# A change to a kernel

A Trainium2 kernel in raw Bass. Each change is traced through the code before it is run; then its result is given, and at the end why.

## The inputs

The reference program's inputs, by name, type and shape:

~~~text
x: float32 [8, 112, 256]
ctx_1024: float32 [8, 375, 256]
mask_SxS2_ik0: int32 [112, 375]
L0_attn_w_qkv: float32 [256, 768]
L0_attn_b_qkv: float32 [768]
L0_attn_w_out: float32 [256, 256]
L0_attn_b_out: float32 [256]
L0_xattn_Wq: float32 [256, 256]
L0_xattn_Wk: float32 [256, 256]
L0_xattn_Wv: float32 [256, 256]
L0_ffn_W1: float32 [1024, 256]
L0_ffn_b1: float32 [1024]
L0_ffn_W2: float32 [256, 1024]
L0_ffn_b2: float32 [256]
~~~

## The kernel

This version passes the check below. Parts that the changes do not touch are left out, as marked.

~~~python
from contextlib import ExitStack
import concourse.bass as bass
from concourse import mybir
ALU = mybir.AluOpType
ACT = mybir.ActivationFunctionType
AX = mybir.AxisListType
F32 = mybir.dt.float32
F32R = mybir.dt.float32r
BF16 = mybir.dt.bfloat16
I32 = mybir.dt.int32
B, S, D = 8, 112, 256
T = B * S
P = 128
KD = D // P
NH, DH = 16, 16
S2 = 375
CC, CP = 3, 125
F = 1024
FB = F // P
TC = 512
HALVES = 2
HB = B // HALVES
HT = HB * S
NG, GH = 4, 4
QUAD = 32
MAGIC = 0x5F3759DF
STRIDE, WINDOW = 32, 64
EPS = 1e-5
BIG = -1.0e30
PARTS = 3
QK = 6 * DH
QKM = QK + 2
Q_RUNS = [(0, 0, 3), (3, 0, 2), (5, 0, 1)]
K_RUNS = [(b, p, 1) for b, p in enumerate((0, 0, 0, 1, 1, 2))]
def build(nc, x, ctx_rows, ctx_cols, mask, w_qkv, b_qk, b_v, w_out, b_out, wq, wk, wv_t,
          w1_t, b1, w2_t, b2, eye, eye_b, k_ones, band, band_t, out):
    with ExitStack() as stack:
        def sb(name, shape, dt=F32, where=stack):
            return where.enter_context(nc.sbuf_tensor(name, shape, dt))
        def bank(name):
            return stack.enter_context(nc.psum_tensor(name, [P, 512], F32))
        def sem(name):
            return stack.enter_context(nc.semaphore(name))
# ... lines 44 to 48 left out
        bqk_s = sb("bqk_s", [P, 4])
        bv_s = sb("bv_s", [S, D])
        bout_s = sb("bout_s", [S, D])
        b1_s = sb("b1_s", [P, FB])
        b2_s = sb("b2_s", [S, D])
        eye_s = sb("eye_s", [P, P])
        eyeb_s = sb("eyeb_s", [P, P], BF16)
        band_s = sb("band_s", [S, S], BF16)
        bandt_s = sb("bandt_s", [S, S], BF16)
        ones_s = sb("ones_s", [P, P])
        mask_i = sb("mask_i", [S, S2], I32)
        mask_s = sb("mask_s", [S, S2])
        x_s = sb("x_s", [S, B, D])
        x1_s = sb("x1_s", [S, B, D])
        xn_s = sb("xn_s", [S, B, D])
# ... lines 64 to 67 left out
        tmp = sb("tmp", [S, 2, B])
        v_s = sb("v_s", [S, B, NH, DH + 1])
        nmax = sb("nmax", [S, NH])
        shift = sb("shift", [NH, 2, S], BF16)
        pt_s = sb("pt_s", [S, 2, GH, S])
        ov_s = sb("ov_s", [P, NG, S])
        rec_s = sb("rec_s", [S, NH])
        o_s = sb("o_s", [S, D])
        ot_s = sb("ot_s", [P, KD, S])
        xr_s = sb("xr_s", [S, D])
        xt_s = sb("xt_s", [P, KD, S])
        tt_s = sb("tt_s", [P, KD, S])
        sc_s = sb("sc_s", [S, S2])
        p2_s = sb("p2_s", [S, S2])
        red_s = sb("red_s", [S, 2])
        rec2_s = sb("rec2_s", [S, 2])
        p2t_s = sb("p2t_s", [CP, CC, S])
        y_s = sb("y_s", [S, D])
        yt_s = sb("yt_s", [P, KD, S])
        w1_s = sb("w1_s", [P, KD, F])
        w2_s = sb("w2_s", [P, FB, D])
        w1_r = sb("w1_r", [P, KD, F], F32R)
        w2_r = sb("w2_r", [P, FB, D], F32R)
        wsum = sb("wsum", [P, 2, 2])
        thr = sb("thr", [P, 2, 3])
        low_s = sb("low_s", [P, 2, TC])
        with ExitStack() as first:
            wqkv_s = sb("wqkv_s", [P, KD, 3 * D], F32, first)
            xn_t = sb("xn_t", [P, KD, T], F32, first)
            part_s = sb("part_s", [P, 2, PARTS, HT], BF16, first)
            rest_s = sb("rest_s", [P, 2, HT], F32, first)
        ctx_r = sb("ctx_r", [CP, B * CC, D])
        with ExitStack() as early:
            q_st = sb("q_st", [QKM, NH, T], BF16, early)
            k_st = sb("k_st", [QKM, NH, T], BF16, early)
            ctx_t = sb("ctx_t", [P, KD, B * S2], F32, early)
        xh_t = sb("xh_t", [P, KD, T], F32R)
        xl_t = sb("xl_t", [P, KD, T], F32R)
        h_s = sb("h_s", [P, 2, HT])
        hh_s = sb("hh_s", [P, FB, T], F32R)
        hl_s = sb("hl_s", [P, FB, T], F32R)
        parts_d = nc.dram_tensor("parts_d", (2, PARTS, P, 2, T), BF16, kind="Internal").ap()
        banks = [bank(f"bank{i}") for i in range(8)]
        def sems(names):
            return [sem(n) for n in names.split()]
        ld_eye, ld_x0, ld_x1, ld_qk, ld_v, ld_c, ld_wx, ld_ctx = sems(
            "ld_eye ld_x0 ld_x1 ld_qk ld_v ld_c ld_wx ld_ctx")
        ld_x = [ld_x0, ld_x1]
        ld_w = sems("ld_w1 ld_w2")
        ones_ok, vones_ok, kones_ok, mask_ok, ovz_ok = sems("ones_ok vones_ok kones_ok mask_ok ovz_ok")
        st_ok, mv_ok, var_ok, root_ok, xn_ok = sems("st_ok mv_ok var_ok root_ok xn_ok")
        xnp_ok, xnt_ok, qkp_ok, p1_ok, r1_ok, p2_ok, p3_ok, vp_ok, v_ok, xb_ok = sems(
            "xnp_ok xnt_ok qkp_ok p1_ok r1_ok p2_ok p3_ok vp_ok v_ok xb_ok")
        pw_ok = sems("pw_ok0 pw_ok1")
        qk_ld = sems("qk_ld0 qk_ld1")
        wa_p, wa_ok, ws_ok, wsp_ok, thr_sum, thr_ok, low_ok, tern_ok = sems(
            "wa_p wa_ok ws_ok wsp_ok thr_sum thr_ok low_ok tern_ok")
        s_ok, max_ok, mt_ok, sh_ok, sl_ok, shift_ld = sems("s_ok max_ok mt_ok sh_ok sl_ok shift_ld")
        st_p, exp_ok, pv_ok, ov_ok, op_ok, rec_ok, o_ok, otp_ok, ot_ok, ao_ok, x1_ok = sems(
            "st_p exp_ok pv_ok ov_ok op_ok rec_ok o_ok otp_ok ot_ok ao_ok x1_ok")
        xr_ok, xtp_ok, xt_ok, ttp_ok, tt_ok, s2_ok, sc_ok, nm2_ok, e2_ok, r2_ok = sems(
            "xr_ok xtp_ok xt_ok ttp_ok tt_ok s2_ok sc_ok nm2_ok e2_ok r2_ok")
        ptp_ok, pt_ok, yp_ok, y_ok, ytp_ok, yt_ok, co_ok, x2_ok = sems(
            "ptp_ok pt_ok yp_ok y_ok ytp_ok yt_ok co_ok x2_ok")
        x3p_ok, x3h_ok, x3l_ok, hp_ok, h_ok, hh_ok, hl_ok, f_ok, y2_ok, xb2_ok, st_out = sems(
            "x3p_ok x3h_ok x3l_ok hp_ok h_ok hh_ok hl_ok f_ok y2_ok xb2_ok st_out")
        def after(eng, signal, count):
            if count > 0:
                eng.wait_ge(signal, count)
        V0, OV, OP, SMALL, AO = 4, 4, 5, 6, 7
        XT, TT, SC, PT, YY, YT, CO = 0, 1, 2, 3, 4, 5, 6
        HID = (2, 7)
        OUT = (3, 4, 5, 6)
        block = stack.enter_context(nc.Block())
        @block.sync
        def _(sp):
            for h in range(HALVES):
                sp.dma_start(x_s[:, HB * h:HB * h + HB, :],
                             x[HB * h:HB * h + HB].rearrange("b s d -> s b d")).then_inc(ld_x[h], 16)
                if h == 0:
                    sp.dma_start(wqkv_s[:, :, 0:2 * D],
                                 w_qkv[:, 0:2 * D].rearrange("(k p) e -> p k e", p=P)).then_inc(ld_qk, 16)
                    sp.dma_start(bqk_s[:], b_qk).then_inc(ld_qk, 16)
            sp.dma_start(wqkv_s[:, :, 2 * D:3 * D],
                         w_qkv[:, 2 * D:3 * D].rearrange("(k p) e -> p k e", p=P)).then_inc(ld_v, 16)
            sp.dma_start(bv_s[:], b_v.partition_broadcast(S)).then_inc(ld_v, 16)
            for w, src in ((wq_s, wq), (wk_s, wk), (wvt_s, wv_t), (wout_s, w_out)):
                sp.dma_start(w[:], src.rearrange("(k p) e -> p k e", p=P)).then_inc(ld_wx, 16)
            for h in range(HALVES):
                for m in range(4):
                    n = 4 * h + m
                    sp.wait_ge(p3_ok, n + 1)
                    sp.dma_start(parts_d[m // 2, :, :, m % 2, HT * h:HT * h + HT].rearrange("c p t -> p c t"),
                                 part_s[:, n % 2]).then_inc(pw_ok[n % 2], 16)
                    if m % 2:
                        side = m // 2
                        for p in range(2):
                            sp.wait_ge(pw_ok[p], 16 * (2 * h + side + 1))
                        dst, runs = ((q_st, Q_RUNS), (k_st, K_RUNS))[side]
                        for row, part, count in runs:
                            sp.dma_start(
                                dst[DH * row:DH * (row + count), :, HT * h:HT * h + HT],
                                parts_d[side, part:part + count, :, :, HT * h:HT * h + HT].rearrange(
                                    "c (d g) k t -> (c d) (g k) t", d=DH)).then_inc(qk_ld[h], 16)
            for b in range(B):
                sp.wait_ge(sl_ok, b + 1)
                for r in range(2):
                    sp.dma_start(q_st[QK + r:QK + r + 1, :, S * b:S * b + S],
                                 shift[:, r, :]).then_inc(shift_ld, 16)
            for b in range(B):
                sp.wait_ge(y2_ok, b + 1)
                sp.dma_start(out[b], x_s[:, b, :]).then_inc(st_out, 16)
            sp.wait_ge(st_out, 16 * B)
        @block.gpsimd
        def _(pool):
            pool.dma_start(eye_s[:], eye).then_inc(ld_eye, 16)
            for dst, src in ((eyeb_s, eye_b), (band_s, band), (bandt_s, band_t), (mask_i, mask),
                             (bout_s, b_out.partition_broadcast(S)), (b2_s, b2.partition_broadcast(S)), (b1_s, b1)):
                pool.dma_start(dst[:], src).then_inc(ld_c, 16)
            pool.memset(ones_s[:], 1.0).then_inc(ones_ok, 1)
            pool.memset(v_s[:, :, :, DH:DH + 1], 1.0).then_inc(vones_ok, 1)
            pool.dma_start(k_st[QK:QKM].rearrange("p h t -> p (h t)"), k_ones).then_inc(kones_ok, 16)
            pool.wait_ge(qk_ld[0], 16 * (len(Q_RUNS) + len(K_RUNS)))
            pool.dma_start(w1_s[:], w1_t.rearrange("(k p) f -> p k f", p=P)).then_inc(ld_w[0], 16)
            pool.wait_ge(qk_ld[1], 16 * (len(Q_RUNS) + len(K_RUNS)))
            pool.dma_start(w2_s[:], w2_t.rearrange("(k p) d -> p k d", p=P)).then_inc(ld_w[1], 16)
            for k in range(KD):
                pool.dma_start(ctx_t[:, k, :], ctx_cols[P * k:P * k + P, :]).then_inc(ld_ctx, 16)
            pool.wait_ge(qkp_ok, 8)
            pool.wait_ge(vp_ok, B)
            for p in range(2):
                pool.wait_ge(pw_ok[p], 16 * 4)
            pool.wait_ge(p3_ok, 8)
            for h in range(HALVES):
                n = B * CC // HALVES
                pool.dma_start(ctx_r[:, n * h:n * h + n, :],
                               ctx_rows.rearrange("(c p) d -> p c d", p=CP)[:, n * h:n * h + n, :]).then_inc(ld_ctx, 16)
            pool.wait_ge(ld_c, 16 * 7)
            pool.wait_ge(xn_ok, B)
            for b in range(B):
                pool.tensor_tensor(x_s[:, b, :], x_s[:, b, :], bout_s[:], ALU.add).then_inc(xb_ok, 1)
            pool.wait_ge(thr_ok, 4)
            for i, (w, t) in enumerate(((w1_s, w1_r), (w2_s, w2_r))):
                wf = w[:].rearrange("p a b -> p (a b)")
                tf = t[:].rearrange("p a b -> p (a b)")
                for c in range(KD * F // TC):
                    n = KD * F // TC * i + c
                    sl = slice(TC * c, TC * c + TC)
                    after(pool, tern_ok, n - 1)
                    pool.tensor_scalar(low_s[:, c % 2, :], wf[:, sl], thr[:, i, 2:3], None, ALU.is_lt).then_inc(low_ok, 1)
                    pool.tensor_scalar(wf[:, sl], wf[:, sl], thr[:, i, 1:2], None, ALU.is_gt).then_inc(low_ok, 1)
                    pool.wait_ge(low_ok, 2 * n + 2)
                    pool.tensor_tensor(tf[:, sl], wf[:, sl], low_s[:, c % 2, :], ALU.subtract).then_inc(tern_ok, 1)
            for b in range(B):
                pool.wait_ge(x2_ok, b + 1)
                pool.tensor_tensor(x_s[:, b, :], x1_s[:, b, :], b2_s[:], ALU.add).then_inc(xb2_ok, 1)
        @block.scalar
        def _(act):
            def wide(n):
                return banks[n][:, 0:KD * S].rearrange("p (k s) -> p k s", k=KD)
            act.wait_ge(ld_qk, 32)
            for h in range(HALVES):
                for k in range(KD):
                    act.wait_ge(xnp_ok, KD * h + k + 1)
                    act.copy(xn_t[:, k, HT * h:HT * h + HT], banks[k][:, 0:HT]).then_inc(xnt_ok, 1)
                for m in range(4):
                    n = 4 * h + m
                    act.wait_ge(qkp_ok, n + 1)
                    after(act, pw_ok[n % 2], 16 * (n // 2))
                    act.activation(part_s[:, n % 2, 0, :], banks[2 + n % 2][:, 0:HT], ACT.Identity,
                                   bias=bqk_s[:, m:m + 1]).then_inc(p1_ok, 1)
                    act.wait_ge(r1_ok, n + 1)
                    act.copy(part_s[:, n % 2, 1, :], rest_s[:, n % 2, :]).then_inc(p2_ok, 1)
            for k in range(KD):
                act.wait_ge(wa_p, k + 1)
                act.copy(wa_s[:, k, :], banks[6 + k][:, 0:D]).then_inc(wa_ok, 1)
            def shift_high(b):
                act.wait_ge(mt_ok, b + 1)
                after(act, shift_ld, 32 * b)
                act.copy(shift[:, 0, :], banks[SMALL][0:NH, 0:S]).then_inc(sh_ok, 1)
            def values_out(b):
                act.wait_ge(pv_ok, NG * b + NG)
                after(act, op_ok, b)
                act.copy(ov_s[:], banks[OV][:, 0:NG * S].rearrange("p (g s) -> p g s", g=NG)).then_inc(ov_ok, 1)
            def probs(b, g):
                n = NG * b + g
                act.wait_ge(st_p, n + 1)
                after(act, pv_ok, n - 1)
                act.activation(pt_s[:, g % 2, :, :],
                               banks[2 + g % 2][0:S, 0:GH * S].rearrange("p (h s) -> p h s", h=GH),
                               ACT.Exp, scale=DH ** -0.5).then_inc(exp_ok, 1)
            def heads_out(b):
                act.wait_ge(otp_ok, b + 1)
                after(act, ao_ok, b)
                act.copy(ot_s[:], wide(SMALL)).then_inc(ot_ok, 1)
            def a_slot(b):
                if 0 <= b - 1 < B:
                    shift_high(b - 1)
                if 0 <= b - 3 < B:
                    values_out(b - 3)
                if 0 <= b - 2 < B:
                    probs(b - 2, 0)
                    probs(b - 2, 1)
                if 0 <= b - 3 < B:
                    heads_out(b - 3)
                if 0 <= b - 2 < B:
                    probs(b - 2, 2)
                    probs(b - 2, 3)
            def norm_out(b):
                act.wait_ge(xtp_ok, b + 1)
                after(act, ttp_ok, b)
                act.copy(xt_s[:], wide(XT)).then_inc(xt_ok, 1)
            def query_out(b):
                act.wait_ge(ttp_ok, b + 1)
                after(act, s2_ok, b)
                act.copy(tt_s[:], wide(TT)).then_inc(tt_ok, 1)
            def x_slot(b):
                if 0 <= b - 1 < B:
                    act.wait_ge(ptp_ok, b)
                    after(act, yp_ok, b - 1)
                    act.copy(p2t_s[:], banks[PT][0:CP, 0:CC * S].rearrange("p (c s) -> p c s", c=CC)).then_inc(pt_ok, 1)
                if b + 1 < B:
                    norm_out(b + 1)
# ... lines 291 to 304 left out
                if 0 <= b - 1 < B:
                    act.wait_ge(ytp_ok, b)
                    after(act, co_ok, b - 1)
                    act.copy(yt_s[:], wide(YT)).then_inc(yt_ok, 1)
            def ffn_in(h):
                for k in range(KD):
                    act.wait_ge(x3p_ok, KD * h + k + 1)
                    act.copy(xh_t[:, k, HT * h:HT * h + HT], banks[k][:, 0:HT]).then_inc(x3h_ok, 1)
            def ffn_hidden(h, f):
                n = FB * h + f
                act.wait_ge(hp_ok, n + 1)
                after(act, hl_ok, n - 1)
                act.activation(h_s[:, n % 2, :], banks[HID[n % 2]][:, 0:HT], ACT.Gelu,
                               bias=b1_s[:, f:f + 1]).then_inc(h_ok, 1)
            for b in range(B + 1):
                a_slot(b)
# ... lines 321 to 324 left out
            for b in range(B + 1):
                if b == B:
                    ffn_in(0)
                x_slot(b)
            act.wait_ge(ld_c, 16 * 7)
            for f in range(FB):
                ffn_hidden(0, f)
# ... lines 332 to 335 left out
        def _(dve):
            def row_stats(n, b):
                dve.bn_stats(stats[:, n, b, :], (x_s if n == 0 else x1_s)[:, b, :]).then_inc(st_ok, 1)
            def inverse_root(n, h):
                cols = slice(HB * h, HB * h + HB)
                call = HALVES * n + h
                dve.wait_ge(st_ok, HB * (call + 1))
                for b in range(HB * h, HB * h + HB):
                    dve.bn_aggr(mv[:, n, b, :], stats[:, n, b, :]).then_inc(mv_ok, 1)
                dve.wait_ge(mv_ok, HB * (call + 1))
                v = var[:, n, cols]
                dve.tensor_scalar(v, mv[:, n, cols, 1], EPS, None, ALU.add).then_inc(var_ok, 1)
                dve.wait_ge(var_ok, call + 1)
                dve.tensor_scalar(root[:, n, 0, cols].bitcast(I32), v.bitcast(I32), -0.5, float(MAGIC),
                                  ALU.mult, ALU.add).then_inc(root_ok, 1)
                for i in range(3):
                    y, done = root[:, n, i, cols], 10 * call + 3 * i
                    dve.wait_ge(root_ok, done + 1)
                    dve.tensor_tensor(tmp[:, 0, cols], y, y, ALU.mult).then_inc(root_ok, 1)
                    dve.wait_ge(root_ok, done + 2)
                    dve.scalar_tensor_tensor(tmp[:, 1, cols], tmp[:, 0, cols], -0.5, v,
                                             ALU.mult, ALU.mult).then_inc(root_ok, 1)
                    dve.wait_ge(root_ok, done + 3)
                    dve.scalar_tensor_tensor(root[:, n, i + 1, cols], tmp[:, 1, cols], 1.5, y,
                                             ALU.add, ALU.mult).then_inc(root_ok, 1)
                dve.wait_ge(root_ok, 10 * (call + 1))
            def normalize(dst, n, b, signal):
                dve.tensor_scalar(dst, (x_s if n == 0 else x1_s)[:, b, :], mv[:, n, b, 0:1], root[:, n, 3, b:b + 1],
                                  ALU.subtract, ALU.mult).then_inc(signal, 1)
            for h in range(HALVES):
                dve.wait_ge(ld_x[h], 16)
                for b in range(HB * h, HB * h + HB):
                    row_stats(0, b)
                inverse_root(0, h)
                for b in range(HB * h, HB * h + HB):
                    normalize(xn_s[:, b, :], 0, b, xn_ok)
            for n in range(8):
                dve.wait_ge(p1_ok, n + 1)
                dve.scalar_tensor_tensor(rest_s[:, n % 2, :], banks[2 + n % 2][:, 0:HT], bqk_s[:, n % 4:n % 4 + 1],
                                         part_s[:, n % 2, 0, :], ALU.add, ALU.subtract).then_inc(r1_ok, 1)
                dve.wait_ge(p2_ok, n + 1)
                dve.tensor_tensor(part_s[:, n % 2, 2, :], rest_s[:, n % 2, :], part_s[:, n % 2, 1, :],
                                  ALU.subtract).then_inc(p3_ok, 1)
            dve.wait_ge(ld_v, 32)
            for b in range(B):
                dve.wait_ge(vp_ok, b + 1)
                dve.tensor_tensor(v_s[:, b, :, 0:DH], banks[V0 + b % 2][0:S, 0:D].rearrange("p (h d) -> p h d", h=NH),
                                  bv_s[:].rearrange("p (h d) -> p h d", h=NH), ALU.add).then_inc(v_ok, 1)
            dve.wait_ge(v_ok, B)
            dve.memset(banks[OV][:, 0:NG * S], 0.0).then_inc(ovz_ok, 1)
            dve.wait_ge(ld_c, 16 * 7)
            dve.tensor_scalar(mask_s[:], mask_i[:], 0.0, BIG, ALU.is_equal, ALU.mult).then_inc(mask_ok, 1)
            def weight_sum(i, k):
                dve.wait_ge(ld_w[i], 16)
                w = (w1_s, w2_s)[i]
                dve.tensor_reduce(wsum[:, i, k:k + 1], w[:].rearrange("p a b -> p (a b)")[:, F * k:F * k + F],
                                  AX.X, ALU.add, apply_absolute_value=True).then_inc(ws_ok, 1)
            def thresholds():
                dve.wait_ge(wsp_ok, 1)
                for i in range(2):
                    dve.tensor_reduce(thr[:, i, 0:1], banks[AO][:, 2 * i:2 * i + 2], AX.X, ALU.add).then_inc(thr_sum, 1)
                    dve.wait_ge(thr_sum, 2 * i + 1)
                    dve.tensor_scalar(thr[:, i, 0:1], thr[:, i, 0:1], 1.0 / (F * D), 1e-8,
                                      ALU.mult, ALU.max).then_inc(thr_sum, 1)
                    dve.wait_ge(thr_sum, 2 * i + 2)
                    for j, c in ((1, 0.5), (2, -0.5)):
                        dve.tensor_scalar(thr[:, i, j:j + 1], thr[:, i, 0:1], c, None, ALU.mult).then_inc(thr_ok, 1)
            def shift_low(b):
                dve.wait_ge(sh_ok, b + 1)
                dve.tensor_tensor(shift[:, 1, :], banks[SMALL][0:NH, 0:S], shift[:, 0, :], ALU.subtract).then_inc(sl_ok, 1)
            def row_max(b, g):
                dve.wait_ge(s_ok, NG * b + g + 1)
                if g == 0:
                    after(dve, mt_ok, b)
                dve.tensor_reduce(nmax[:, GH * g:GH * g + GH],
                                  banks[g % 2][0:S, 0:GH * S].rearrange("p (h s) -> p h s", h=GH),
                                  AX.X, ALU.max, negate=True).then_inc(max_ok, 1)
            def divide(b):
                dve.wait_ge(op_ok, b + 1)
                after(dve, otp_ok, b)
                o = banks[OP][0:S, :].rearrange("p (h d) -> p h d", d=QUAD)
                dve.reciprocal(rec_s[:], o[:, :, DH]).then_inc(rec_ok, 1)
                dve.wait_ge(rec_ok, b + 1)
                dve.tensor_tensor(o_s[:].rearrange("p (h d) -> p h d", h=NH), o[:, :, 0:DH],
                                  rec_s[:].unsqueeze(2).to_broadcast([S, NH, DH]), ALU.mult).then_inc(o_ok, 1)
            def residual(b):
                dve.wait_ge(ao_ok, b + 1)
                dve.wait_ge(xb_ok, b + 1)
                dve.tensor_tensor(x1_s[:, b, :], banks[AO][0:S, 0:D], x_s[:, b, :], ALU.add).then_inc(x1_ok, 1)
                dve.wait_ge(x1_ok, b + 1)
                row_stats(1, b)
            def a_slot(b):
                if 0 <= b - 1 < B:
                    shift_low(b - 1)
                if b < B:
                    row_max(b, 0)
                if 0 <= b - 3 < B:
                    divide(b - 3)
                if b < B:
                    for g in range(1, NG):
                        row_max(b, g)
                if 0 <= b - 3 < B:
                    residual(b - 3)
            def norm_rows(b):
                after(dve, xtp_ok, b)
                normalize(xr_s[:], 1, b, xr_ok)
            def x_slot(b):
                if b < B:
                    dve.wait_ge(s2_ok, b + 1)
                    after(dve, e2_ok, b)
                    dve.scalar_tensor_tensor(sc_s[:], banks[SC][0:S, 0:S2], D ** -0.5, mask_s[:],
                                             ALU.mult, ALU.add).then_inc(sc_ok, 1)
                    dve.wait_ge(sc_ok, b + 1)
                    dve.tensor_reduce(red_s[:, 0:1], sc_s[:], AX.X, ALU.max, negate=True).then_inc(nm2_ok, 1)
                if b + 2 < B:
                    norm_rows(b + 2)
# ... lines 452 to 455 left out
                if 0 <= b - 2 < B:
                    dve.wait_ge(co_ok, b - 1)
                    dve.tensor_tensor(x1_s[:, b - 2, :], banks[CO][0:S, 0:D], x1_s[:, b - 2, :], ALU.add).then_inc(x2_ok, 1)
                    dve.wait_ge(x2_ok, b - 1)
                    row_stats(2, b - 2)
            def ffn_norm(h):
                inverse_root(2, h)
                for b in range(HB * h, HB * h + HB):
                    normalize(xn_s[:, b, :], 2, b, xn_ok)
            def ffn_in(h):
                for k in range(KD):
                    dve.wait_ge(x3h_ok, KD * h + k + 1)
                    dve.tensor_tensor(xl_t[:, k, HT * h:HT * h + HT], banks[k][:, 0:HT],
                                      xh_t[:, k, HT * h:HT * h + HT].bitcast(F32), ALU.subtract).then_inc(x3l_ok, 1)
            def ffn_hidden(h, f):
                n = FB * h + f
                toks = slice(HT * h, HT * h + HT)
                dve.wait_ge(h_ok, n + 1)
                dve.tensor_copy(hh_s[:, f, toks], h_s[:, n % 2, :]).then_inc(hh_ok, 1)
                dve.wait_ge(hh_ok, n + 1)
                dve.tensor_tensor(hl_s[:, f, toks], h_s[:, n % 2, :], hh_s[:, f, toks].bitcast(F32),
                                  ALU.subtract).then_inc(hl_ok, 1)
            def ffn_out(b):
                dve.wait_ge(f_ok, b + 1)
                dve.wait_ge(xb2_ok, b + 1)
                dve.tensor_tensor(x_s[:, b, :], banks[OUT[b % 4]][0:S, 0:D], x_s[:, b, :], ALU.add).then_inc(y2_ok, 1)
            for b in range(B):
                a_slot(b)
# ... lines 484 to 496 left out
            for b in range(B + 2):
                if b == HB + 2:
                    dve.wait_ge(xnp_ok, 4)
                    ffn_norm(0)
                x_slot(b)
# ... lines 502 to 507 left out
            for f in range(FB):
                ffn_hidden(1, f)
                if f % 2:
                    ffn_out(f // 2)
            for b in range(HB, B):
                ffn_out(b)
        @block.tensor
        def _(pe):
            def rows_to_columns(h, first, signal):
                for k in range(KD):
                    for i in range(HB):
                        pe.wait_ge(xn_ok, first + HB * h + i + 1)
                        mm = pe.transpose(banks[k][:, S * i:S * i + S],
                                          xn_s[:, HB * h + i, P * k:P * k + P], eye_s[0:S, 0:S])
                    mm.then_inc(signal, 1)
            def split_over_k(out, lhs, rhs):
                for k in range(KD):
                    mm = pe.matmul(out, lhs(k), rhs(k), start=(k == 0), stop=(k == KD - 1))
                return mm
            pe.wait_ge(ld_eye, 16)
            for h in range(HALVES):
                after(pe, xnt_ok, KD * h)
                rows_to_columns(h, 0, xnp_ok)
                if h == 0:
                    pe.wait_ge(ld_qk, 32)
                pe.wait_ge(xnt_ok, KD * h + KD)
                for m in range(4):
                    n = 4 * h + m
                    after(pe, r1_ok, n - 1)
                    split_over_k(banks[2 + n % 2][:, 0:HT], lambda k: wqkv_s[:, k, P * m:P * m + P],
                                 lambda k: xn_t[:, k, HT * h:HT * h + HT]).then_inc(qkp_ok, 1)
            pe.wait_ge(ld_v, 32)
            for b in range(B):
                after(pe, v_ok, b - 1)
                split_over_k(banks[V0 + b % 2][0:S, 0:D], lambda k: xn_t[:, k, S * b:S * b + S],
                             lambda k: wqkv_s[:, k, 2 * D:3 * D]).then_inc(vp_ok, 1)
            pe.wait_ge(ld_wx, 64)
            for m in range(KD):
                split_over_k(banks[6 + m][:, 0:D], lambda k: wq_s[:, k, P * m:P * m + P],
                             lambda k: wk_s[:, k, :]).then_inc(wa_p, 1)
            def masked_scores(bank, mask, left, right, toks, g, deep, signal):
                s = banks[bank][0:S, 0:GH * S]
                pe.matmul(s, eyeb_s[0:S, 0:S], mask[:].unsqueeze(1).to_broadcast([S, GH, S]), start=True, stop=False)
                for i in range(GH):
                    mm = pe.matmul(s[:, S * i:S * i + S], left[0:deep, GH * g + i, toks], right[0:deep, GH * g + i, toks],
                                   start=False, stop=(i == GH - 1))
                mm.then_inc(signal, 1)
            def scores(b, g):
                after(pe, max_ok, NG * b + g - 1)
                masked_scores(g % 2, band_s, q_st, k_st, slice(S * b, S * b + S), g, QK, s_ok)
            def scores_t(b, g):
                if g == 0:
                    pe.wait_ge(shift_ld, 32 * (b + 1))
                after(pe, exp_ok, NG * b + g - 1)
                masked_scores(2 + g % 2, bandt_s, k_st, q_st, slice(S * b, S * b + S), g, QKM, st_p)
            def values(b, g):
                pe.wait_ge(exp_ok, NG * b + g + 1)
                if g == 0:
                    after(pe, ov_ok, b)
                for i in range(GH):
                    mm = pe.matmul(banks[OV][QUAD * i:QUAD * i + DH + 1, S * g:S * g + S], v_s[:, b, GH * g + i, :],
                                   pt_s[:, g % 2, i, :], start=True, stop=True)
                mm.then_inc(pv_ok, 1)
            def values_to_rows(b):
                pe.wait_ge(ov_ok, b + 1)
                after(pe, o_ok, b)
                for g in range(NG):
                    mm = pe.transpose(banks[OP][0:S, P * g:P * g + P], ov_s[:, g, :], eye_s[:])
                mm.then_inc(op_ok, 1)
            def heads_to_columns(b):
                pe.wait_ge(o_ok, b + 1)
                pe.wait_ge(sl_ok, min(B, b + 3))
                for k in range(KD):
                    mm = pe.transpose(banks[SMALL][:, S * k:S * k + S], o_s[:, P * k:P * k + P], eye_s[0:S, 0:S])
                mm.then_inc(otp_ok, 1)
            def max_to_columns(b):
                pe.wait_ge(max_ok, NG * b + NG)
                after(pe, sl_ok, b)
                after(pe, ot_ok, b - 2)
                pe.transpose(banks[SMALL][0:NH, 0:S], nmax[:], eye_s[0:S, 0:S]).then_inc(mt_ok, 1)
            def project(b):
                pe.wait_ge(ot_ok, b + 1)
                after(pe, x1_ok, b)
                split_over_k(banks[AO][0:S, 0:D], lambda k: ot_s[:, k, :], lambda k: wout_s[:, k, :]).then_inc(ao_ok, 1)
            def a_slot(b):
                for g in range(NG):
                    if b < B:
                        scores(b, g)
                    if 0 <= b - 2 < B:
                        scores_t(b - 2, g)
                        if g:
                            values(b - 2, g - 1)
                    if 0 <= b - 3 < B:
                        if g == 0:
                            values_to_rows(b - 3)
                        if g == 1:
                            heads_to_columns(b - 3)
                        if g == 3:
                            project(b - 3)
                if 0 <= b - 2 < B:
                    values(b - 2, NG - 1)
                if b < B:
                    max_to_columns(b)
            def norm_to_columns(b):
                pe.wait_ge(xr_ok, b + 1)
                after(pe, xt_ok, b)
                for k in range(KD):
                    mm = pe.transpose(banks[XT][:, S * k:S * k + S], xr_s[:, P * k:P * k + P], eye_s[0:S, 0:S])
                mm.then_inc(xtp_ok, 1)
            def queries(b):
                pe.wait_ge(xt_ok, b + 1)
                after(pe, tt_ok, b)
                for m in range(KD):
                    mm = split_over_k(banks[TT][:, S * m:S * m + S], lambda k: wa_s[:, k, P * m:P * m + P],
                                      lambda k: xt_s[:, k, :])
                mm.then_inc(ttp_ok, 1)
            def x_slot(b):
# ... lines 625 to 630 left out
                if b < B:
                    pe.wait_ge(tt_ok, b + 1)
                    after(pe, sc_ok, b)
                    split_over_k(banks[SC][0:S, 0:S2], lambda k: tt_s[:, k, :],
                                 lambda k: ctx_t[:, k, S2 * b:S2 * b + S2]).then_inc(s2_ok, 1)
                if b + 1 < B:
                    norm_to_columns(b + 1)
# ... lines 638 to 646 left out
                if 0 <= b - 2 < B:
                    pe.wait_ge(yt_ok, b - 1)
                    after(pe, x2_ok, b - 2)
                    split_over_k(banks[CO][0:S, 0:D], lambda k: yt_s[:, k, :], lambda k: wvt_s[:, k, :]).then_inc(co_ok, 1)
                if 0 <= b - 1 < B:
                    pe.wait_ge(y_ok, b)
# ... lines 653 to 656 left out
            def ffn_in(h):
                after(pe, x3l_ok, KD * h)
                rows_to_columns(h, B, x3p_ok)
            def ffn_hidden(h, f):
                n = FB * h + f
                if f == 0:
                    pe.wait_ge(x3l_ok, KD * h + KD)
                after(pe, h_ok, n - 1)
                for k in range(KD):
                    for j, part in enumerate((xh_t, xl_t)):
                        mm = pe.matmul(banks[HID[n % 2]][:, 0:HT], w1_r[:, k, P * f:P * f + P],
                                       part[:, k, HT * h:HT * h + HT], start=(k == 0 and j == 0),
                                       stop=(k == KD - 1 and j == 1))
                mm.then_inc(hp_ok, 1)
            def ffn_out(b):
                after(pe, y2_ok, b - 3)
                for f in range(FB):
                    pe.wait_ge(hl_ok, FB * (b // HB) + f + 1)
                    for j, part in enumerate((hh_s, hl_s)):
                        mm = pe.matmul(banks[OUT[b % 4]][0:S, 0:D], part[:, f, S * b:S * b + S], w2_r[:, f, :],
                                       start=(f == 0 and j == 0), stop=(f == FB - 1 and j == 1))
                mm.then_inc(f_ok, 1)
            pe.wait_ge(ld_c, 16 * 7)
            pe.wait_ge(vones_ok, 1)
            pe.wait_ge(kones_ok, 16)
            pe.wait_ge(ovz_ok, 1)
            pe.wait_ge(r1_ok, 8)
            pe.wait_ge(wa_ok, KD)
            for b in range(B + 1):
                if b % HB == 0 and b < B:
                    pe.wait_ge(qk_ld[b // HB], 16 * (len(Q_RUNS) + len(K_RUNS)))
                if b == 6:
                    pe.wait_ge(thr_ok, 4)
                a_slot(b)
                if b == 5:
                    pe.wait_ge(ws_ok, 4)
                    pe.wait_ge(ones_ok, 1)
                    pe.wait_ge(x1_ok, 3)
                    pe.matmul(banks[AO][:, 0:4], ones_s[:], wsum[:].rearrange("p a b -> p (a b)"),
                              start=True, stop=True).then_inc(wsp_ok, 1)
            norm_to_columns(0)
            a_slot(B + 1)
            queries(0)
            pe.wait_ge(ld_ctx, 64)
            a_slot(B + 2)
            for b in range(B + 2):
                if b == B:
                    ffn_in(0)
                x_slot(b)
            pe.wait_ge(tern_ok, 2 * KD * F // TC)
            for f in range(FB):
                ffn_hidden(0, f)
            ffn_in(1)
            for f in range(FB):
                ffn_hidden(1, f)
                if f % 2:
                    ffn_out(f // 2)
            for b in range(HB, B):
                ffn_out(b)
def kernel(**inputs):
# ... lines 717 to 719 left out
    def rows(a):
        return np.ascontiguousarray(a)
# ... lines 722 to 728 left out
    band = np.where(allowed, 0.0, BIG).astype(bf16)
# ... lines 730 to 754 left out
    aps = {name: nc.dram_tensor(name, a.shape, mybir.dt.from_np(a.dtype), kind="ExternalInput").ap()
           for name, a in arrays.items()}
    out = nc.dram_tensor("out", (B, S, D), F32, kind="ExternalOutput").ap()
# ... lines 758 to 760 left out
~~~

## The check

Each version is built for the chip and then run in the instruction-level simulator with its race detector on. The run must end, and the outputs must be finite and agree with the reference within bounds. A version can fail by a data race, a semaphore race, a deadlock, NaN or inf, wrong values, a read of memory that it has not written, or a refusal by the build. The simulator fills memory that was never written with NaN and refuses most reads of bytes that still belong to an earlier tile. The race detector takes semaphore waits and drains, with what follows from them, as order. Queue order serves between TensorE's matmuls and transposes, except in the row-tile case below; on another engine it does not order a compute instruction's write after an earlier compute instruction's read, whatever the distance. It also counts as data races, when nothing orders them, two engines on one PSUM bank and 32-partition quadrant, reads included; two matmuls from different row tiles of one tiling mode into one bank and quadrant; and two Pool instructions in which different Q7 cores both read or both write the same 16 partitions, the cores being counted from each operand's start partition. A wait on an engine's compute instruction covers its earlier compute instructions. Most reads of SBUF or PSUM bytes last written under another tensor's name are refused, padding included.

## Change 1, to the kernel above

~~~diff
--- before.py
+++ after.py
@@ -74,11 +74,8 @@
         rec_s = sb("rec_s", [S, NH])
         o_s = sb("o_s", [S, D])
         ot_s = sb("ot_s", [P, KD, S])
-        xr_s = sb("xr_s", [S, D])
         xt_s = sb("xt_s", [P, KD, S])
         tt_s = sb("tt_s", [P, KD, S])
-        sc_s = sb("sc_s", [S, S2])
-        p2_s = sb("p2_s", [S, S2])
         red_s = sb("red_s", [S, 2])
         rec2_s = sb("rec2_s", [S, 2])
         p2t_s = sb("p2t_s", [CP, CC, S])
@@ -94,9 +91,12 @@
         with ExitStack() as first:
             wqkv_s = sb("wqkv_s", [P, KD, 3 * D], F32, first)
             xn_t = sb("xn_t", [P, KD, T], F32, first)
-            part_s = sb("part_s", [P, 2, PARTS, HT], BF16, first)
+            part_s = sb("part_s", [P, 4, PARTS, HT], BF16, first)
             rest_s = sb("rest_s", [P, 2, HT], F32, first)
         ctx_r = sb("ctx_r", [CP, B * CC, D])
+        sc_s = sb("sc_s", [S, S2])
+        p2_s = sb("p2_s", [S, S2])
+        xr_s = sb("xr_s", [S, D])
         with ExitStack() as early:
             q_st = sb("q_st", [QKM, NH, T], BF16, early)
             k_st = sb("k_st", [QKM, NH, T], BF16, early)
@@ -118,7 +118,7 @@
         st_ok, mv_ok, var_ok, root_ok, xn_ok = sems("st_ok mv_ok var_ok root_ok xn_ok")
         xnp_ok, xnt_ok, qkp_ok, p1_ok, r1_ok, p2_ok, p3_ok, vp_ok, v_ok, xb_ok = sems(
             "xnp_ok xnt_ok qkp_ok p1_ok r1_ok p2_ok p3_ok vp_ok v_ok xb_ok")
-        pw_ok = sems("pw_ok0 pw_ok1")
+        pw_ok = sems("pw_ok0 pw_ok1 pw_ok2 pw_ok3")
         qk_ld = sems("qk_ld0 qk_ld1")
         wa_p, wa_ok, ws_ok, wsp_ok, thr_sum, thr_ok, low_ok, tern_ok = sems(
             "wa_p wa_ok ws_ok wsp_ok thr_sum thr_ok low_ok tern_ok")
@@ -154,21 +154,15 @@
             for w, src in ((wq_s, wq), (wk_s, wk), (wvt_s, wv_t), (wout_s, w_out)):
                 sp.dma_start(w[:], src.rearrange("(k p) e -> p k e", p=P)).then_inc(ld_wx, 16)
             for h in range(HALVES):
-                for m in range(4):
-                    n = 4 * h + m
-                    sp.wait_ge(p3_ok, n + 1)
-                    sp.dma_start(parts_d[m // 2, :, :, m % 2, HT * h:HT * h + HT].rearrange("c p t -> p c t"),
-                                 part_s[:, n % 2]).then_inc(pw_ok[n % 2], 16)
-                    if m % 2:
-                        side = m // 2
-                        for p in range(2):
-                            sp.wait_ge(pw_ok[p], 16 * (2 * h + side + 1))
-                        dst, runs = ((q_st, Q_RUNS), (k_st, K_RUNS))[side]
-                        for row, part, count in runs:
-                            sp.dma_start(
-                                dst[DH * row:DH * (row + count), :, HT * h:HT * h + HT],
-                                parts_d[side, part:part + count, :, :, HT * h:HT * h + HT].rearrange(
-                                    "c (d g) k t -> (c d) (g k) t", d=DH)).then_inc(qk_ld[h], 16)
+                for side in range(2):
+                    for m in (2 * side, 2 * side + 1):
+                        sp.wait_ge(pw_ok[m], 16 * (h + 1))
+                    dst, runs = ((q_st, Q_RUNS), (k_st, K_RUNS))[side]
+                    for row, part, count in runs:
+                        sp.dma_start(
+                            dst[DH * row:DH * (row + count), :, HT * h:HT * h + HT],
+                            parts_d[side, part:part + count, :, :, HT * h:HT * h + HT].rearrange(
+                                "c (d g) k t -> (c d) (g k) t", d=DH)).then_inc(qk_ld[h], 16)
             for b in range(B):
                 sp.wait_ge(sl_ok, b + 1)
                 for r in range(2):
@@ -180,34 +174,9 @@
             sp.wait_ge(st_out, 16 * B)
         @block.gpsimd
         def _(pool):
-            pool.dma_start(eye_s[:], eye).then_inc(ld_eye, 16)
-            for dst, src in ((eyeb_s, eye_b), (band_s, band), (bandt_s, band_t), (mask_i, mask),
-                             (bout_s, b_out.partition_broadcast(S)), (b2_s, b2.partition_broadcast(S)), (b1_s, b1)):
-                pool.dma_start(dst[:], src).then_inc(ld_c, 16)
-            pool.memset(ones_s[:], 1.0).then_inc(ones_ok, 1)
-            pool.memset(v_s[:, :, :, DH:DH + 1], 1.0).then_inc(vones_ok, 1)
-            pool.dma_start(k_st[QK:QKM].rearrange("p h t -> p (h t)"), k_ones).then_inc(kones_ok, 16)
-            pool.wait_ge(qk_ld[0], 16 * (len(Q_RUNS) + len(K_RUNS)))
-            pool.dma_start(w1_s[:], w1_t.rearrange("(k p) f -> p k f", p=P)).then_inc(ld_w[0], 16)
-            pool.wait_ge(qk_ld[1], 16 * (len(Q_RUNS) + len(K_RUNS)))
-            pool.dma_start(w2_s[:], w2_t.rearrange("(k p) d -> p k d", p=P)).then_inc(ld_w[1], 16)
-            for k in range(KD):
-                pool.dma_start(ctx_t[:, k, :], ctx_cols[P * k:P * k + P, :]).then_inc(ld_ctx, 16)
-            pool.wait_ge(qkp_ok, 8)
-            pool.wait_ge(vp_ok, B)
-            for p in range(2):
-                pool.wait_ge(pw_ok[p], 16 * 4)
-            pool.wait_ge(p3_ok, 8)
-            for h in range(HALVES):
-                n = B * CC // HALVES
-                pool.dma_start(ctx_r[:, n * h:n * h + n, :],
-                               ctx_rows.rearrange("(c p) d -> p c d", p=CP)[:, n * h:n * h + n, :]).then_inc(ld_ctx, 16)
-            pool.wait_ge(ld_c, 16 * 7)
-            pool.wait_ge(xn_ok, B)
-            for b in range(B):
-                pool.tensor_tensor(x_s[:, b, :], x_s[:, b, :], bout_s[:], ALU.add).then_inc(xb_ok, 1)
-            pool.wait_ge(thr_ok, 4)
-            for i, (w, t) in enumerate(((w1_s, w1_r), (w2_s, w2_r))):
+            def ternary(i):
+                pool.wait_ge(thr_ok, 4)
+                w, t = ((w1_s, w1_r), (w2_s, w2_r))[i]
                 wf = w[:].rearrange("p a b -> p (a b)")
                 tf = t[:].rearrange("p a b -> p (a b)")
                 for c in range(KD * F // TC):
@@ -218,6 +187,40 @@
                     pool.tensor_scalar(wf[:, sl], wf[:, sl], thr[:, i, 1:2], None, ALU.is_gt).then_inc(low_ok, 1)
                     pool.wait_ge(low_ok, 2 * n + 2)
                     pool.tensor_tensor(tf[:, sl], wf[:, sl], low_s[:, c % 2, :], ALU.subtract).then_inc(tern_ok, 1)
+            pool.dma_start(eye_s[:], eye).then_inc(ld_eye, 16)
+            for dst, src in ((eyeb_s, eye_b), (band_s, band), (bandt_s, band_t), (mask_i, mask),
+                             (bout_s, b_out.partition_broadcast(S)), (b2_s, b2.partition_broadcast(S)), (b1_s, b1)):
+                pool.dma_start(dst[:], src).then_inc(ld_c, 16)
+            pool.memset(ones_s[:], 1.0).then_inc(ones_ok, 1)
+            pool.memset(v_s[:, :, :, DH:DH + 1], 1.0).then_inc(vones_ok, 1)
+            pool.dma_start(k_st[QK:QKM].rearrange("p h t -> p (h t)"), k_ones).then_inc(kones_ok, 16)
+            for n in range(8):
+                h, m = n // 4, n % 4
+                pool.wait_ge(p3_ok, n + 1)
+                pool.dma_start(parts_d[m // 2, :, :, m % 2, HT * h:HT * h + HT].rearrange("c p t -> p c t"),
+                               part_s[:, m]).then_inc(pw_ok[m], 16)
+            pool.wait_ge(qk_ld[0], 16 * (len(Q_RUNS) + len(K_RUNS)))
+            for k in range(KD):
+                pool.dma_start(w1_s[:, k, :], w1_t[P * k:P * k + P, :]).then_inc(ld_w[0], 16)
+            for k in range(KD):
+                pool.dma_start(w2_s[:, FB // 2 * k:FB // 2 * (k + 1), :],
+                               w2_t.rearrange("(k p) d -> p k d", p=P)[:, FB // 2 * k:FB // 2 * (k + 1), :]).then_inc(ld_w[1], 16)
+            pool.wait_ge(ld_c, 16 * 7)
+            pool.wait_ge(xn_ok, B)
+            for b in range(B):
+                pool.tensor_tensor(x_s[:, b, :], x_s[:, b, :], bout_s[:], ALU.add).then_inc(xb_ok, 1)
+            pool.wait_ge(qk_ld[1], 16 * (len(Q_RUNS) + len(K_RUNS)))
+            pool.wait_ge(qkp_ok, 8)
+            pool.wait_ge(vp_ok, B)
+            pool.wait_ge(p3_ok, 8)
+            for b in range(B):
+                pool.wait_ge(shift_ld, 32 * (b + 1))
+                pool.dma_start(ctx_t[:, :, S2 * b:S2 * b + S2],
+                               ctx_cols[:, S2 * b:S2 * b + S2].rearrange("(k p) t -> p k t", p=P)).then_inc(ld_ctx, 16)
+                pool.dma_start(ctx_r[:, CC * b:CC * b + CC, :],
+                               ctx_rows.rearrange("(c p) d -> p c d", p=CP)[:, CC * b:CC * b + CC, :]).then_inc(ld_ctx, 16)
+                if b >= 6:
+                    ternary(b - 6)
             for b in range(B):
                 pool.wait_ge(x2_ok, b + 1)
                 pool.tensor_tensor(x_s[:, b, :], x1_s[:, b, :], b2_s[:], ALU.add).then_inc(xb2_ok, 1)
@@ -225,19 +228,32 @@
         def _(act):
             def wide(n):
                 return banks[n][:, 0:KD * S].rearrange("p (k s) -> p k s", k=KD)
-            act.wait_ge(ld_qk, 32)
-            for h in range(HALVES):
+            def rows_out(h):
                 for k in range(KD):
                     act.wait_ge(xnp_ok, KD * h + k + 1)
                     act.copy(xn_t[:, k, HT * h:HT * h + HT], banks[k][:, 0:HT]).then_inc(xnt_ok, 1)
-                for m in range(4):
-                    n = 4 * h + m
-                    act.wait_ge(qkp_ok, n + 1)
-                    after(act, pw_ok[n % 2], 16 * (n // 2))
-                    act.activation(part_s[:, n % 2, 0, :], banks[2 + n % 2][:, 0:HT], ACT.Identity,
-                                   bias=bqk_s[:, m:m + 1]).then_inc(p1_ok, 1)
-                    act.wait_ge(r1_ok, n + 1)
-                    act.copy(part_s[:, n % 2, 1, :], rest_s[:, n % 2, :]).then_inc(p2_ok, 1)
+            def first_part(n):
+                act.wait_ge(qkp_ok, n + 1)
+                after(act, pw_ok[n % 4], 16 * (n // 4))
+                act.activation(part_s[:, n % 4, 0, :], banks[2 + n % 2][:, 0:HT], ACT.Identity,
+                               bias=bqk_s[:, n % 4:n % 4 + 1]).then_inc(p1_ok, 1)
+            def second_part(n):
+                act.wait_ge(r1_ok, n + 1)
+                act.copy(part_s[:, n % 4, 1, :], rest_s[:, n % 2, :]).then_inc(p2_ok, 1)
+            rows_out(0)
+            act.wait_ge(ld_qk, 32)
+            first_part(0)
+            for n in range(1, 4):
+                if n == 2:
+                    rows_out(1)
+                first_part(n)
+                second_part(n - 1)
+            second_part(3)
+            first_part(4)
+            for n in range(5, 8):
+                first_part(n)
+                second_part(n - 1)
+            second_part(7)
             for k in range(KD):
                 act.wait_ge(wa_p, k + 1)
                 act.copy(wa_s[:, k, :], banks[6 + k][:, 0:D]).then_inc(wa_ok, 1)
@@ -369,24 +385,40 @@
                 inverse_root(0, h)
                 for b in range(HB * h, HB * h + HB):
                     normalize(xn_s[:, b, :], 0, b, xn_ok)
-            for n in range(8):
+            def remainder(n):
                 dve.wait_ge(p1_ok, n + 1)
+                after(dve, p3_ok, n - 1)
                 dve.scalar_tensor_tensor(rest_s[:, n % 2, :], banks[2 + n % 2][:, 0:HT], bqk_s[:, n % 4:n % 4 + 1],
-                                         part_s[:, n % 2, 0, :], ALU.add, ALU.subtract).then_inc(r1_ok, 1)
+                                         part_s[:, n % 4, 0, :], ALU.add, ALU.subtract).then_inc(r1_ok, 1)
+            def third_part(n):
                 dve.wait_ge(p2_ok, n + 1)
-                dve.tensor_tensor(part_s[:, n % 2, 2, :], rest_s[:, n % 2, :], part_s[:, n % 2, 1, :],
+                dve.tensor_tensor(part_s[:, n % 4, 2, :], rest_s[:, n % 2, :], part_s[:, n % 4, 1, :],
                                   ALU.subtract).then_inc(p3_ok, 1)
-            dve.wait_ge(ld_v, 32)
-            for b in range(B):
-                dve.wait_ge(vp_ok, b + 1)
-                dve.tensor_tensor(v_s[:, b, :, 0:DH], banks[V0 + b % 2][0:S, 0:D].rearrange("p (h d) -> p h d", h=NH),
-                                  bv_s[:].rearrange("p (h d) -> p h d", h=NH), ALU.add).then_inc(v_ok, 1)
+            def add_value_bias(h):
+                dve.wait_ge(ld_v, 32)
+                for b in range(HB * h, HB * h + HB):
+                    dve.wait_ge(vp_ok, b + 1)
+                    dve.tensor_tensor(v_s[:, b, :, 0:DH],
+                                      banks[V0 + b % 2][0:S, 0:D].rearrange("p (h d) -> p h d", h=NH),
+                                      bv_s[:].rearrange("p (h d) -> p h d", h=NH), ALU.add).then_inc(v_ok, 1)
+            remainder(0)
+            for n in range(1, 4):
+                remainder(n)
+                third_part(n - 1)
+            third_part(3)
+            add_value_bias(0)
+            remainder(4)
+            for n in range(5, 8):
+                remainder(n)
+                third_part(n - 1)
+            third_part(7)
+            add_value_bias(1)
             dve.wait_ge(v_ok, B)
             dve.memset(banks[OV][:, 0:NG * S], 0.0).then_inc(ovz_ok, 1)
             dve.wait_ge(ld_c, 16 * 7)
             dve.tensor_scalar(mask_s[:], mask_i[:], 0.0, BIG, ALU.is_equal, ALU.mult).then_inc(mask_ok, 1)
             def weight_sum(i, k):
-                dve.wait_ge(ld_w[i], 16)
+                dve.wait_ge(ld_w[i], 32)
                 w = (w1_s, w2_s)[i]
                 dve.tensor_reduce(wsum[:, i, k:k + 1], w[:].rearrange("p a b -> p (a b)")[:, F * k:F * k + F],
                                   AX.X, ALU.add, apply_absolute_value=True).then_inc(ws_ok, 1)
@@ -524,23 +556,32 @@
                 for k in range(KD):
                     mm = pe.matmul(out, lhs(k), rhs(k), start=(k == 0), stop=(k == KD - 1))
                 return mm
-            pe.wait_ge(ld_eye, 16)
-            for h in range(HALVES):
-                after(pe, xnt_ok, KD * h)
-                rows_to_columns(h, 0, xnp_ok)
-                if h == 0:
-                    pe.wait_ge(ld_qk, 32)
-                pe.wait_ge(xnt_ok, KD * h + KD)
-                for m in range(4):
-                    n = 4 * h + m
-                    after(pe, r1_ok, n - 1)
-                    split_over_k(banks[2 + n % 2][:, 0:HT], lambda k: wqkv_s[:, k, P * m:P * m + P],
-                                 lambda k: xn_t[:, k, HT * h:HT * h + HT]).then_inc(qkp_ok, 1)
-            pe.wait_ge(ld_v, 32)
-            for b in range(B):
+            def query_key_block(n):
+                h, m = n // 4, n % 4
+                after(pe, r1_ok, n - 1)
+                split_over_k(banks[2 + n % 2][:, 0:HT], lambda k: wqkv_s[:, k, P * m:P * m + P],
+                             lambda k: xn_t[:, k, HT * h:HT * h + HT]).then_inc(qkp_ok, 1)
+            def value_rows(b):
                 after(pe, v_ok, b - 1)
                 split_over_k(banks[V0 + b % 2][0:S, 0:D], lambda k: xn_t[:, k, S * b:S * b + S],
                              lambda k: wqkv_s[:, k, 2 * D:3 * D]).then_inc(vp_ok, 1)
+            pe.wait_ge(ld_eye, 16)
+            rows_to_columns(0, 0, xnp_ok)
+            pe.wait_ge(ld_qk, 32)
+            pe.wait_ge(xnt_ok, KD)
+            query_key_block(0)
+            query_key_block(1)
+            rows_to_columns(1, 0, xnp_ok)
+            query_key_block(2)
+            query_key_block(3)
+            pe.wait_ge(ld_v, 32)
+            for b in range(HB):
+                value_rows(b)
+            pe.wait_ge(xnt_ok, 2 * KD)
+            for n in range(4, 8):
+                query_key_block(n)
+            for b in range(HB, B):
+                value_rows(b)
             pe.wait_ge(ld_wx, 64)
             for m in range(KD):
                 split_over_k(banks[6 + m][:, 0:D], lambda k: wq_s[:, k, P * m:P * m + P],
@@ -697,7 +738,7 @@
             norm_to_columns(0)
             a_slot(B + 1)
             queries(0)
-            pe.wait_ge(ld_ctx, 64)
+            pe.wait_ge(ld_ctx, 32 * B)
             a_slot(B + 2)
             for b in range(B + 2):
                 if b == B:
~~~

### Trace

1. Hunks in order.
- `xr_s`, `sc_s`, `p2_s` leave the base region and come after `ctx_r`. `part_s` grows from 2 to 4 slots.
- `pw_ok` grows from 2 to 4 semaphores.
- SP no longer stores `part_s`. It waits `pw_ok[m] >= 16*(h+1)` and issues the `q_st`/`k_st` loads.
- Pool: `ternary(i)` becomes a function. Pool makes the eight `part_s` stores and splits the w1/w2 loads in two each. The bias adds move earlier. `ctx_t`/`ctx_r` load per batch behind `shift_ld`. Its `pw_ok` waits go.
- ACT splits into `rows_out`, `first_part`, `second_part`, with a skew of one block.
- DVE gets the same skew with `remainder`, `third_part`, and `add_value_bias(h)` per half. `weight_sum` waits for 32.
- PE prologue is interleaved; the `ld_ctx` wait becomes `32 * B`.

2. Layout, bytes per partition from the start of `first`. `wqkv_s` is 2*768*4 = 6144. `xn_t` is 7168, ending at 13312. `part_s` is 4*3*448*2 = 10752, ending at 24064. `rest_s` is 3584, ending at 27648. After `first` closes, `ctx_r` takes 24*256*4 = 24576, `sc_s` ends at 26076, `p2_s` at 27576, `xr_s` at 28600. Is `q_st`, written while `first` is live, clear of it? It starts at 28600 or later, against 27648. Alignment padding only adds to that distance. The three moved tensors leave 4024 bytes below and add 4024 above, so the peak does not grow.

3. New aliases: `ctx_r` covers `wqkv_s`, `xn_t`, `part_s` and 512 bytes of `rest_s`. `sc_s`, `p2_s` and the first bytes of `xr_s` cover the rest of `rest_s`.

4. Is `ctx_r` free when Pool loads it? Pool waits `qkp_ok` 8 and `vp_ok` 8, covering the matmul reads of `wqkv_s` and `xn_t`. `p3_ok` 8 covers DVE on `rest_s` and `part_s`. DVE waited `p2_ok` 8, which covers ACT. The removed `pw_ok` waits covered the DMA reads of `part_s`. They are replaced by `pool.wait_ge(qk_ld[1], 16 * 9)`: of the nine h=1 loads SP issues those of side 1 only after `pw_ok[0..3] >= 32`, and 144 is the full total. The chain reaches every part store.

5. Who first writes `sc_s`? DVE, after `s2_ok`, from PE after `pe.wait_ge(ld_ctx, 256)`, from Pool DMAs after `p3_ok` 8. That orders it behind ACT and DVE reads of `rest_s`. `p2_s` is written in left-out lines (presumably the ACT exponential that signals `e2_ok`); those lines are unchanged. `xr_s` is first written by `norm_rows(0)`, whose call is left out. It needs statistics of `x1_s`, and `inverse_root` waits on `st_ok` for instructions issued after `third_part(7)`; a wait on a later DVE instruction covers that earlier read. ACT's read of `rest_s` was covered by `p2_ok` 8. `xr_s` and `sc_s` are visibly written in full before their reads (`xr_ok`, `sc_ok`), so the old name's bytes are not read through them.

6. ACT against PE, first half. PE: transposes 0, `query_key_block(0)` in bank 2, block 1 in bank 3, then `rows_to_columns(1)` into banks 0 and 1. Could that overwrite banks ACT still reads? `pe.wait_ge(xnt_ok, KD)` came earlier, so both `rows_out(0)` copies are done. Block 2 waits `r1_ok` 1, which implies `p1_ok` 1: bank 2 is free of both readers. Block 3 waits `r1_ok` 2. Values 0..3 read columns up to 448, half 0 only, after `ld_v`.

7. Does the skew deadlock? ACT: first0, first1, second0, rows_out(1), first2, second1, first3, second2, second3, first4. DVE: rem0, rem1, third0, rem2, third1, rem3, third2, third3, bias(0), rem4.
- first2 needs `qkp_ok` 3, from `r1_ok` 1, from rem0, from first0: present.
- third0 needs `p2_ok` 1: second0 precedes rows_out(1), and rows_out(1) needs only transposes from normalised rows, all made before rem0.
- rem3 needs `p3_ok` 2, from third1, from second1, which precedes first3.
- PE's value rows 2 and 3 need `v_ok` 1 and 2, from bias(0), from third3, from second3, which ACT issues before first4.
- first4 then needs block 4, which waits `xnt_ok` 4 and `r1_ok` 3.
- Last: first7 needs `r1_ok` 6, rem7 needs `p3_ok` 6, third5, second5. All are issued earlier.

8. Reuse of `rest_s[n%2]`: remainder(n) waits `p3_ok >= n-1`, meaning third_part(n-2) has read it. n=2 waits 1, n=4 waits 3, n=7 waits 6. ACT's copy of the same slot is behind `p2_ok`. The added wait supplies what queue order on DVE would not.

9. Reuse of `part_s[n%4]`: first_part(4) waits `pw_ok[0] >= 16`, first_part(7) `pw_ok[3] >= 16`. The DVE write of slot 2 follows via `p2_ok`. Can the second store on a semaphore meet SP's wait for 16? Store 4+m needs `p3_ok` 5+m, and so first_part(4+m), which already waited for store m. Never both in flight. `parts_d` reads on side 0 need m = 0, 1 and side 1 need m = 2, 3, as waited. The stores keep BF16 and SBUF to DRAM, legal on the Pool queue.

10. Value banks 4, 5: row 4 waits `v_ok` 3, whose third addition read bank 4. The memset of bank OV waits `v_ok` 8. Banks 2 and 3 at scores are behind `r1_ok` 8, with ACT's reads inside it.

11. Split loads. w1: `[:, k, :]` from rows 128k, shape 128 by 1024. w2: `FB // 2 * k` gives 0:4 and 4:8. Two DMAs share `ld_w[i]`, but the only printed wait is the total, 32. The Trainium skill warns against intermediate counts with shared semaphores; here `ld_ctx` too is waited at 16 DMAs * 16 = 256, its total.

12. Pool order in the main phase. Bias adds need `ld_c` 112 and `xn_ok` 8, both early, and precede the `shift_ld` loop, so `x1_ok` 3 at PE slot 5 can be met. Weight loads also precede, so `ws_ok` 4 can be met. b=0: `shift_ld` 32 comes from SP after `sl_ok` 1. Later shift DMAs cannot fill that count: `shift_high(b)` waits `32*b` before refilling `shift`. b=6 waits 224, needing slot 6 of PE, itself after `thr_ok` 4; then `ternary(0)` runs. b=7 waits 256, from `max_to_columns(7)` in slot 7, before the `ld_ctx` wait. No cycle through PE: the `ld_ctx` wait sits after slot B+1.

13. Ternary numbering: n = 4i + c still runs 0..7 over two calls, `low_ok` reaches 16 and `tern_ok` 8, matching `2 * KD * F // TC`. Batch slices: `ctx_t` columns 375b to 375b+375 and `ctx_r` groups 3b to 3b+3 cover all 3000 columns and 24 groups.

14. Left out: parts of x_slot, the DVE tail and kernel. Nothing printed needs them changed. The riskiest new access is the `ctx_r` load over the larger `part_s`, closed by `pool.wait_ge(qk_ld[1], ...)` through SP's `pw_ok` waits; next, `rest_s` reuse, closed by `after(dve, p3_ok, n - 1)`. The forecast is that the version passes.

Verdict before the run: it passes the check (chance of passing: 88 in 100).

### Result

The version passed the check.

## Why change 1 passed

A near version failed with a data race:

~~~text
RaceCondition: Single-core race (core 0)
WRITE(q_st) without proper synchronization with prior op READ(rest_s) which is DVE instruction #53, but this WRITE is only synchronized with DVE instructions through #51. The current op is SDMA packets on HWDGE queue of SP (qSPDynamicHW) engines 0,1,2,3,4,5,6,7,8,9,10,11,12,13,14,15 (#10 on engine 0).
Prior Instruction I-770 : DVE TensorTensor wait:S[p2_ok]>=3 out=[dt.bfloat16@part_s_set+3584:[[5376, 128], [1, 448]]] in=[dt.float32@rest_s_set:[[896, 128], [1, 448]], dt.bfloat16@part_s_set+3136:[[5376, 128], [1, 448]]] op=AluOpType.subtract  update:S[p3_ok]++1
[cut]
~~~

From that version to this one:

~~~diff
--- before.py
+++ after.py
@@ -75,9 +75,6 @@
         o_s = sb("o_s", [S, D])
         ot_s = sb("ot_s", [P, KD, S])
-        xr_s = sb("xr_s", [S, D])
         xt_s = sb("xt_s", [P, KD, S])
         tt_s = sb("tt_s", [P, KD, S])
-        sc_s = sb("sc_s", [S, S2])
-        p2_s = sb("p2_s", [S, S2])
         red_s = sb("red_s", [S, 2])
         rec2_s = sb("rec2_s", [S, 2])
@@ -98,4 +95,7 @@
             rest_s = sb("rest_s", [P, 2, HT], F32, first)
         ctx_r = sb("ctx_r", [CP, B * CC, D])
+        sc_s = sb("sc_s", [S, S2])
+        p2_s = sb("p2_s", [S, S2])
+        xr_s = sb("xr_s", [S, D])
         with ExitStack() as early:
             q_st = sb("q_st", [QKM, NH, T], BF16, early)
@@ -244,7 +244,12 @@
             act.wait_ge(ld_qk, 32)
             first_part(0)
-            for n in range(1, 8):
+            for n in range(1, 4):
                 if n == 2:
                     rows_out(1)
+                first_part(n)
+                second_part(n - 1)
+            second_part(3)
+            first_part(4)
+            for n in range(5, 8):
                 first_part(n)
                 second_part(n - 1)
~~~

The easiest break is the layout. With four slots, `part_s` takes 10752 bytes per partition and `rest_s` spans 24064 to 27648. `ctx_r` takes only 24576, so a `q_st` placed directly behind it would begin inside `rest_s` slot 0. Moving `sc_s`, `p2_s` and `xr_s` there adds 4024 bytes and starts `q_st` at or beyond 28600.

The near version lacked that move. Its message names `third_part(2)`: `p2_ok` >= 3, output at element 3584 = 2*1344 + 896. The first `q_st` load waits only for `pw_ok[0]` and `pw_ok[1]`, whose stores follow `p3_ok` 1 and 2, so the third subtraction was unordered with it. The rule, from the check and the message, is that a write over aliased bytes needs a wait or an explicit drain, or what follows from them, that orders it after the last compute instruction on each engine that read them. Before the change, `first` ended at 22272, below 24576.

The other differing lines split the ACT loop. The old `range(1, 8)` puts `first_part(4)` before `second_part(3)`. That first part needs PE block 4, behind value row 2, which needs `v_ok` 1. That needs `third_part(3)` and so `second_part(3)`: a cycle. The race was reported first; this deadlock was not run. `second_part(3)` before `first_part(4)` breaks it.

On a chip. No chip run of this version is shown, and a pass in the simulator leaves that open.

The trace in hindsight. Step 2 decided the layout, with 28600 against 27648, and step 7 decided the order by placing second3 before first4. Recounted, the 4024 bytes, the 512 byte overlap, and the waits in steps 7 to 9 all agree with the code. Step 5 rests on left-out lines for the writer of `p2_s` and the call of `norm_rows(0)`. Step 12 also leans on left-out DVE slots for the last shifts and the weight sums. The pass settles both doubts for the simulator.

To carry over. When a buffer in a closed scope grows, add up in bytes where each later tensor now begins and check that its first write waits for the last reader beneath it. When stages are skewed across engines, walk each engine's issue order through the interleaved work for a cycle.
